# First-batch projection reworked so its PSUM accumulators no longer stay in the attention score pool

A Trainium2 kernel in Tile, reviewed for correctness before it was run.

## The reference

~~~python
import numpy as np
import jax
import jax.numpy as jnp
def _softmax(x, axis=-1):
    return jax.nn.softmax(x, axis=axis)
def _gelu(x):
    return jax.nn.gelu(x, approximate=True)
def _silu(x):
    return jax.nn.silu(x)
def _sigmoid(x):
    return jax.nn.sigmoid(x)
def _layernorm(x, axis=-1, eps=1e-05):
    m = jnp.mean(x, axis=axis, keepdims=True)
    v = jnp.var(x, axis=axis, keepdims=True)
    return (x - m) / jnp.sqrt(v + eps)
def _scatter_add(tgt, idx, src, axis=0):
    return tgt.at[idx].add(src)
def _segment_sum(src, seg, n):
    return jax.ops.segment_sum(src, seg, n)
kernel_name = 'mk_flamingo_gated_d1_seqx_r4_439fe1'
def setup_inputs(seed: int=0):
    np.random.seed(seed)
    _w = jnp.asarray
    def _rec_inputs():
        import jax
        import jax.numpy as jnp
        _rk = jax.random.key(seed)
        x = -0.0002928 + 1 * jax.random.normal(jax.random.fold_in(_rk, 1), (8, 256, 512), jnp.float32)
        _lenS = 256 - jax.random.randint(jax.random.fold_in(_rk, 7), (8,), 0, max(1, 256 // 4) + 1, jnp.int32)
        _lenS2 = 256 - jax.random.randint(jax.random.fold_in(_rk, 8), (8,), 0, max(1, 256 // 4) + 1, jnp.int32)
        _ctx_2048P = jax.random.normal(jax.random.fold_in(_rk, 11), (8, 16, 512), jnp.float32)
        _ctx_2048c = jax.random.dirichlet(jax.random.fold_in(_rk, 511), 0.3 * jnp.ones((16,), jnp.float32), (8, 256))
        _ctx_2048t = jnp.einsum('bsk,bkd->bsd', _ctx_2048c, _ctx_2048P)
        _ctx_2048t = _ctx_2048t * jax.lax.rsqrt(jnp.mean(jnp.square(_ctx_2048t)) + 1e-12) * 0.953939
        ctx_2048 = -1.39393e-06 + 0.999914 * (_ctx_2048t + 0.3 * jax.random.normal(jax.random.fold_in(_rk, 611), (8, 256, 512), jnp.float32))
        _g = jax.random.normal(jax.random.fold_in(_rk, 9001), (2, 1), jnp.float32)
        _g = jnp.sign(_g) * jnp.maximum(jnp.abs(_g), 1.0) + (_g == 0) * 1.0
        g_xattn = _g[0]
        g_ffn = _g[1]
        return (x, ctx_2048, g_xattn, g_ffn)
    x, ctx_2048, g_xattn, g_ffn = _rec_inputs()
    def _L0_xattn_setup():
        import jax, jax.numpy as jnp
        import numpy as np
        HID = 512
        H = 32
        HK = 8
        G = H // HK
        D = HID // H
        T = 256
        W_ATT = 64
        W_SSM = 64
        def _heads(x, n):
            B, Tt, _ = x.shape
            return x.reshape(B, Tt, n, D).transpose(0, 2, 1, 3)
        def _attend(q, k, v):
            pos = jnp.arange(T)
            rel = pos[None, :] - pos[:, None]
            slopes = jnp.power(2.0, -8.0 * jnp.arange(H, dtype=jnp.float32) / H)
            alibi = slopes[:, None, None] * rel.astype(jnp.float32)
            bias = jnp.concatenate([alibi, alibi], axis=-1)
            delta = -rel
            ssm_mask = (delta >= 0) & (delta < W_SSM)
            att_mask = (delta >= 0) & (delta < W_ATT)
            mask = jnp.concatenate([ssm_mask, att_mask], axis=-1)
            scores = jnp.einsum('bhqd,bhkd->bhqk', q, k) / np.sqrt(D).astype(np.float32)
            scores = scores + bias[None]
            scores = jnp.where(mask[None, None], scores, -jnp.inf)
            wei = jax.nn.softmax(scores, axis=-1)
            return jnp.einsum('bhqk,bhkd->bhqd', wei, v)
        key = jax.random.key(seed)
        ks = jax.random.split(key, 8)
        s = lambda fan_in: 1.0 / np.sqrt(fan_in)
        return {'hidden_states': jax.random.normal(ks[0], (2, T, HID), jnp.float32), 'ssm_states': jax.random.normal(ks[1], (2, T, HID), jnp.float32), 'Wq': jax.random.normal(ks[2], (2 * HID, HID), jnp.float32) * s(2 * HID), 'Wk': jax.random.normal(ks[3], (HID, HK * D), jnp.float32) * s(HID), 'Wv': jax.random.normal(ks[4], (HID, HK * D), jnp.float32) * s(HID), 'Wsk': jax.random.normal(ks[5], (HID, HK * D), jnp.float32) * s(HID), 'Wsv': jax.random.normal(ks[6], (HID, HK * D), jnp.float32) * s(HID), 'Wo': jax.random.normal(ks[7], (HID, HID), jnp.float32) * s(HID)}
    _L0_xattn_all = _L0_xattn_setup()
    _L0_xattn_in = {k: v for k, v in _L0_xattn_all.items() if k in ('Wq', 'Wk', 'Wv', 'Wsk', 'Wsv', 'Wo')}
    del _L0_xattn_all
    def _L0_ffn_setup():
        import jax, jax.numpy as jnp
        import numpy as np
        H = 512
        I = 256
        K = 8
        E = 128
        TOPK = 4
        EPS = 1e-08
        key = jax.random.key(seed)
        ks = jax.random.split(key, 10)
        s = 0.02
        return {'x': jax.random.normal(ks[0], (4, 512, H), jnp.float32), 'w_router': jax.random.normal(ks[1], (H, E), jnp.float32) * s, 'w_gate': jax.random.normal(ks[2], (H, K * I), jnp.float32) * s, 'w_up': jax.random.normal(ks[3], (H, K * I), jnp.float32) * s, 'w_down': jax.random.normal(ks[4], (I, H), jnp.float32) * s, 'amplitudes': jax.random.normal(ks[5], (E, K, 2), jnp.float32) * 0.1, 'expert_scale': jnp.ones((E,), jnp.float32), 'shared_w_gate': jax.random.normal(ks[6], (H, 2 * I), jnp.float32) * s, 'shared_w_up': jax.random.normal(ks[7], (H, 2 * I), jnp.float32) * s, 'shared_w_down': jax.random.normal(ks[8], (2 * I, H), jnp.float32) * s}
    _L0_ffn_all = _L0_ffn_setup()
    _L0_ffn_in = {k: v for k, v in _L0_ffn_all.items() if k in ('w_router', 'w_gate', 'w_up', 'w_down', 'amplitudes', 'expert_scale', 'shared_w_gate', 'shared_w_up', 'shared_w_down')}
    del _L0_ffn_all
    return {'x': x, 'ctx_2048': ctx_2048, 'g_xattn': g_xattn, 'g_ffn': g_ffn, 'L0_xattn_Wq': _L0_xattn_in['Wq'], 'L0_xattn_Wk': _L0_xattn_in['Wk'], 'L0_xattn_Wv': _L0_xattn_in['Wv'], 'L0_xattn_Wsk': _L0_xattn_in['Wsk'], 'L0_xattn_Wsv': _L0_xattn_in['Wsv'], 'L0_xattn_Wo': _L0_xattn_in['Wo'], 'L0_ffn_w_router': _L0_ffn_in['w_router'], 'L0_ffn_w_gate': _L0_ffn_in['w_gate'], 'L0_ffn_w_up': _L0_ffn_in['w_up'], 'L0_ffn_w_down': _L0_ffn_in['w_down'], 'L0_ffn_amplitudes': _L0_ffn_in['amplitudes'], 'L0_ffn_expert_scale': _L0_ffn_in['expert_scale'], 'L0_ffn_shared_w_gate': _L0_ffn_in['shared_w_gate'], 'L0_ffn_shared_w_up': _L0_ffn_in['shared_w_up'], 'L0_ffn_shared_w_down': _L0_ffn_in['shared_w_down']}
def reference(x, ctx_2048, g_xattn, g_ffn, L0_xattn_Wq, L0_xattn_Wk, L0_xattn_Wv, L0_xattn_Wsk, L0_xattn_Wsv, L0_xattn_Wo, L0_ffn_w_router, L0_ffn_w_gate, L0_ffn_w_up, L0_ffn_w_down, L0_ffn_amplitudes, L0_ffn_expert_scale, L0_ffn_shared_w_gate, L0_ffn_shared_w_up, L0_ffn_shared_w_down):
    import jax
    import jax.numpy as jnp
    def _L0_xattn_ref(hidden_states, ssm_states, Wq, Wk, Wv, Wsk, Wsv, Wo):
        import jax, jax.numpy as jnp
        import numpy as np
        HID = 512
        H = 32
        HK = 8
        G = H // HK
        D = HID // H
        T = 256
        W_ATT = 64
        W_SSM = 64
        def _heads(x, n):
            B, Tt, _ = x.shape
            return x.reshape(B, Tt, n, D).transpose(0, 2, 1, 3)
        def _attend(q, k, v):
            pos = jnp.arange(T)
            rel = pos[None, :] - pos[:, None]
            slopes = jnp.power(2.0, -8.0 * jnp.arange(H, dtype=jnp.float32) / H)
            alibi = slopes[:, None, None] * rel.astype(jnp.float32)
            bias = jnp.concatenate([alibi, alibi], axis=-1)
            delta = -rel
            ssm_mask = (delta >= 0) & (delta < W_SSM)
            att_mask = (delta >= 0) & (delta < W_ATT)
            mask = jnp.concatenate([ssm_mask, att_mask], axis=-1)
            scores = jnp.einsum('bhqd,bhkd->bhqk', q, k) / np.sqrt(D).astype(np.float32)
            scores = scores + bias[None]
            scores = jnp.where(mask[None, None], scores, -jnp.inf)
            wei = jax.nn.softmax(scores, axis=-1)
            return jnp.einsum('bhqk,bhkd->bhqd', wei, v)
        B = hidden_states.shape[0]
        q = _heads(jnp.concatenate([ssm_states, hidden_states], axis=-1) @ Wq, H)
        k = _heads(hidden_states @ Wk, HK)
        v = _heads(hidden_states @ Wv, HK)
        ssm_k = _heads(ssm_states @ Wsk, HK)
        ssm_v = _heads(ssm_states @ Wsv, HK)
        rep = lambda x: jnp.repeat(x, G, axis=1)
        kcat = jnp.concatenate([rep(ssm_k), rep(k)], axis=2)
        vcat = jnp.concatenate([rep(ssm_v), rep(v)], axis=2)
        o = _attend(q, kcat, vcat)
        o = o.transpose(0, 2, 1, 3).reshape(B, T, HID)
        return o @ Wo
    def _L0_ffn_ref(x, w_router, w_gate, w_up, w_down, amplitudes, expert_scale, shared_w_gate, shared_w_up, shared_w_down):
        import jax, jax.numpy as jnp
        import numpy as np
        H = 512
        I = 256
        K = 8
        E = 128
        TOPK = 4
        EPS = 1e-08
        B, S, _ = x.shape
        T = B * S
        xt = x.reshape(T, H)
        probs = jax.nn.softmax(xt @ w_router, axis=-1)
        topk_p, topk_idx = jax.lax.top_k(probs, TOPK)
        topk_w = topk_p / (jnp.sum(topk_p, axis=-1, keepdims=True) + EPS)
        gate = (xt @ w_gate).reshape(T, K, I)
        up = (xt @ w_up).reshape(T, K, I)
        basis = jax.nn.silu(gate) * up
        p = amplitudes[..., 0] ** 2 + amplitudes[..., 1] ** 2
        mix = p / (jnp.sum(p, axis=-1, keepdims=True) + EPS)
        mix_sel = mix[topk_idx]
        mixed = jnp.einsum('tek,tki->tei', mix_sel, basis)
        down = jnp.einsum('tei,ih->teh', mixed, w_down)
        coeff = topk_w * expert_scale[topk_idx]
        out = jnp.einsum('teh,te->th', down, coeff)
        shared = jax.nn.silu(xt @ shared_w_gate) * (xt @ shared_w_up) @ shared_w_down
        out = out + shared
        return out.reshape(B, S, H)
    x = x + jnp.tanh(g_xattn[0]) * _L0_xattn_ref(_layernorm(x, axis=-1), ctx_2048, L0_xattn_Wq, L0_xattn_Wk, L0_xattn_Wv, L0_xattn_Wsk, L0_xattn_Wsv, L0_xattn_Wo)
    x = x + jnp.tanh(g_ffn[0]) * _L0_ffn_ref(_layernorm(x, axis=-1), L0_ffn_w_router, L0_ffn_w_gate, L0_ffn_w_up, L0_ffn_w_down, L0_ffn_amplitudes, L0_ffn_expert_scale, L0_ffn_shared_w_gate, L0_ffn_shared_w_up, L0_ffn_shared_w_down)
    return x
_drawn_inputs = setup_inputs
def setup_inputs(seed=0):
    import zlib
    import numpy as np
    out = dict(_drawn_inputs(seed))
    spreads = {'L0_ffn_expert_scale': (1.0, 0.6)}
    factors = {'L0_ffn_w_router': 8.0,
     'L0_ffn_w_gate': 4.714,
     'L0_ffn_w_up': 4.611,
     'L0_ffn_w_down': 4.605,
     'L0_ffn_amplitudes': 8.0,
     'L0_ffn_shared_w_gate': 2.822,
     'L0_ffn_shared_w_up': 2.763,
     'L0_ffn_shared_w_down': 2.768}
    for name, (base, spread) in spreads.items():
        noise = np.random.default_rng([zlib.crc32(name.encode()), seed]).standard_normal(out[name].shape)
        drawn = base * np.exp(spread * noise) if base else spread * noise
        out[name] = jnp.asarray(drawn.astype(out[name].dtype))
    for name, factor in factors.items():
        out[name] = (out[name] * factor).astype(out[name].dtype)
    return out
~~~

## The kernel before

This version deadlocked:

~~~text
DeadlockException: Deadlock detected!
Tile sc_0_0_3_300 (needed by I-304, InstMatmult from kernel.py::448) is waiting for a slot of tag 'sc' of pool 'ps_sc' (bufs=4); all of that tag's slots are held by pk_0_225, sc_0_0_0_297, sc_0_0_1_298, sc_0_0_2_299.
If the tiles on a line above must be live at the same time, raise bufs= for their tag or give some of them another tag.
  line 973, in kernel: with tile.TileContext(nc) as tc:
~~~

~~~python
from contextlib import ExitStack
from itertools import chain
import concourse.bass as bass
import concourse.tile as tile
from concourse import mybir
from concourse._compat import with_exitstack
from concourse.masks import make_identity
F32 = mybir.dt.float32
I32 = mybir.dt.int32
AF = mybir.ActivationFunctionType
ALU = mybir.AluOpType
AX = mybir.AxisListType
P = 128
B, T, HID = 8, 256, 512
NT = T // P
NC = HID // P
H, HK, D = 32, 8, 16
G = H // HK
NPAIR = HK // 2
Q = 32
NB = T // Q
NW = 3
WIN = 64
COLS = 2 * NW * Q
NK, I = 8, 256
E, TOPK = 128, 4
SI = 512
NSI = SI // P
LN_EPS, EPS = 1e-5, 1e-8
MASKED = 1e32
@with_exitstack
def gated_block(
    ctx: ExitStack,
    tc: tile.TileContext,
    x: bass.AP,
    context_t: bass.AP,
    g_xattn: bass.AP,
    g_ffn: bass.AP,
    wq: bass.AP,
    wk: bass.AP,
    wv: bass.AP,
    wsk: bass.AP,
    wsv: bass.AP,
    wo: bass.AP,
    w_router: bass.AP,
    w_gate: bass.AP,
    w_up: bass.AP,
    w_down: bass.AP,
    amplitudes: bass.AP,
    expert_scale: bass.AP,
    sw_gate: bass.AP,
    sw_up: bass.AP,
    sw_down: bass.AP,
    out: bass.AP,
):
    nc = tc.nc
    const = ctx.enter_context(tc.tile_pool(name="const", bufs=1))
    one = ctx.enter_context(tc.tile_pool(name="one", bufs=1))
    two = ctx.enter_context(tc.tile_pool(name="two", bufs=2))
    three = ctx.enter_context(tc.tile_pool(name="three", bufs=3))
    four = ctx.enter_context(tc.tile_pool(name="four", bufs=4))
    small = ctx.enter_context(tc.tile_pool(name="small", bufs=4))
    PS = bass.MemoryType.PSUM
    ps_sc = ctx.enter_context(tc.tile_pool(name="ps_sc", bufs=4, space=PS))
    ps_one = ctx.enter_context(tc.tile_pool(name="ps_one", bufs=1, space=PS))
    ps_gu = ctx.enter_context(tc.tile_pool(name="ps_gu", bufs=1, space=PS))
    sums = ctx.enter_context(
        tc.tile_pool(name="sums", bufs=1, space=bass.MemoryType.DRAM)
    )
    turns = [0]
    def next_bank(name):
        turns[0] += 1
        return ps_gu.tile([P, 2, T], F32, tag=f"gu{turns[0] % 3}", name=name)
    queue = []
    given = [-1.0]
    now = [0.0]
    GAP = 0.007
    def hold():
        me = object()
        queue.append(me)
        while queue[0] is not me or now[0] < given[0] + GAP:
            yield 0.4
    def give():
        queue.pop(0)
        given[0] = now[0]
    loaded = {}
    def load(b):
        xt = three.tile([P, NT, HID], F32, tag="x", name=f"x_{b}")
        nc.sync.dma_start(xt, x[b].rearrange("(t p) d -> p t d", p=P))
        return xt
    def load_context(b):
        ctT = one.tile([P, NC, T], F32, tag="sT" if b == 1 else "ctT", name=f"ctT_{b}")
        nc.sync.dma_start(ctT, context_t[b].rearrange("(c p) t -> p c t", p=P))
        return ctT
    def weight(src, rows, cols, name, eng):
        t = const.tile([P, rows // P, cols], F32, tag=name, name=name)
        eng.dma_start(t, src.rearrange("(c p) n -> p c n", p=P))
        return t
    x_0 = three.tile([P, NT, HID], F32, tag="x", name="x_0")
    ctT_0 = load_context(0)
    wsk_sb = weight(wsk, HID, HK * D, "wsk", nc.scalar)
    for t in range(NT):
        nc.sync.dma_start(x_0[:, t, :], x[0, t * P : (t + 1) * P, :])
    loaded[0] = x_0, ctT_0
    wq_sb = const.tile([P, 2 * NC, HID], F32, tag="wq", name="wq")
    for half, eng in enumerate((nc.scalar, nc.sync)):
        if half:
            wk_sb = weight(wk, HID, HK * D, "wk", nc.scalar)
        eng.dma_start(
            wq_sb[:, half * NC : (half + 1) * NC, :],
            wq[half * HID : (half + 1) * HID].rearrange("(c p) n -> p c n", p=P),
        )
    wsv_sb = weight(wsv, HID, HK * D, "wsv", nc.scalar)
    wv_sb = weight(wv, HID, HK * D, "wv", nc.sync)
    loaded[1] = load(1), load_context(1)
    ident = const.tile([P, P], F32, tag="ident", name="ident")
    make_identity(nc, ident)
    neghalf = const.tile([P, NT], F32, tag="neghalf", name="neghalf")
    nc.gpsimd.memset(neghalf, -0.5)
    def norm(xt, tiles, name):
        n = len(tiles)
        stats = small.tile([P, NT, 6], F32, tag="stats", name=f"st_{name}")
        mv = small.tile([P, NT, 2], F32, tag="mv", name=f"mv_{name}")
        for j, t in enumerate(tiles):
            nc.vector.bn_stats(stats[:, j, :], xt[:, t, :])
            nc.vector.bn_aggr(mv[:, j, :], stats[:, j, :])
        veps = small.tile([P, NT], F32, tag="veps", name=f"ve_{name}")
        nc.vector.tensor_scalar(veps[:, :n], mv[:, :n, 1], LN_EPS, None, op0=ALU.add)
        rstd = small.tile([P, NT], F32, tag="rstd", name=f"rs_{name}")
        nc.gpsimd.tensor_tensor(rstd[:, :n], veps[:, :n], neghalf[:, :n], ALU.pow)
        def normed():
            xns = []
            for j, t in enumerate(tiles):
                xn = two.tile([P, HID], F32, tag="xn", name=f"xn_{name}_{t}")
                nc.vector.tensor_scalar(
                    xn, xt[:, t, :], mv[:, j, 0:1], rstd[:, j : j + 1],
                    op0=ALU.subtract, op1=ALU.mult,
                )
                xns.append(xn)
            return xns
        return normed
    def transposed(dst, src, t, name, bank):
        pt = bank([P, NC, P], f"tr_{name}_{t}")
        for c in range(NC):
            nc.tensor.transpose(pt[:, c, :], src[:, c * P : (c + 1) * P], ident)
        return lambda: nc.scalar.copy(dst[:, :, t * P : (t + 1) * P], pt)
    first_normed = [norm(loaded[0][0], [t], f"a0_{t}")()[0] for t in range(NT)]
    rows_i = const.tile([P, 1], I32, tag="rows_i", name="rows_i")
    nc.gpsimd.iota(rows_i, pattern=[[0, 1]], base=0, channel_multiplier=1)
    odd_i = const.tile([P, 1], I32, tag="odd_i", name="odd_i")
    nc.vector.tensor_scalar(
        odd_i, rows_i, D, D.bit_length() - 1, op0=ALU.bitwise_and, op1=ALU.logical_shift_right
    )
    kmask = const.tile([P, 2], F32, tag="kmask", name="kmask")
    nc.vector.tensor_copy(kmask[:, 1:2], odd_i)
    nc.vector.tensor_scalar(
        kmask[:, 0:1], kmask[:, 1:2], -1.0, 1.0, op0=ALU.mult, op1=ALU.add
    )
    dist = three.tile([P, NPAIR, COLS], F32, tag="pr", name="dist")[:, 0, : NW * Q]
    slope = const.tile([P, 1], F32, tag="slope", name="slope")
    for g in range(G):
        d = dist[g * Q : (g + 1) * Q, :]
        nc.gpsimd.iota(
            d, pattern=[[-1, NW * Q]], base=WIN, channel_multiplier=1,
            allow_small_or_imprecise_dtypes=True,
        )
        nc.gpsimd.affine_select(
            out=d, in_=d, compare_op=ALU.is_ge, fill=MASKED, base=WIN,
            pattern=[[-1, NW * Q]], channel_multiplier=1,
        )
        nc.gpsimd.affine_select(
            out=d, in_=d, compare_op=ALU.is_ge, fill=MASKED, base=-1,
            pattern=[[1, NW * Q]], channel_multiplier=-1,
        )
        nc.gpsimd.memset(slope[g * Q : (g + 1) * Q, :], 2.0 ** (-8.0 * g / H))
    nbias = const.tile([P, HK, NW * Q], F32, tag="nbias", name="nbias")
    for kv in range(HK):
        nc.gpsimd.tensor_scalar(
            nbias[:, kv], dist, slope, 2.0 ** (-8.0 * G * kv / H), op0=ALU.mult, op1=ALU.mult
        )
    vpad = const.tile([P, NT * 2, (2 * HK + 1) * D], F32, tag="vpad", name="vpad")
    nc.gpsimd.memset(vpad.rearrange("p a n -> p (a n)"), 0.0)
    vbd = const.tile([P, P // Q, NT * 2, HK, 2 * D], F32, tag="vbd", name="vbd")
    gates = const.tile([P, 2], F32, tag="gates", name="gates")
    tg = const.tile([P, 2], F32, tag="tg", name="tg")
    wo_sb = const.tile([P, 2, 2, HID], F32, tag="wo", name="wo")
    mix = const.tile([E, NK], F32, tag="mix", name="mix")
    later = {}
    def other_weights():
        nc.sync.dma_start(gates[:, 0:1], g_xattn.partition_broadcast(P))
        nc.sync.dma_start(gates[:, 1:2], g_ffn.partition_broadcast(P))
        wo_v = wo.rearrange("(c kg r) n -> c r kg n", c=4, kg=4)
        for c in range(4):
            nc.sync.dma_start(
                wo_sb[c * 32 : (c + 1) * 32].rearrange("r kh gp n -> r (kh gp) n"), wo_v[c]
            )
        amp = const.tile([E, NK, 2], F32, tag="amp", name="amp")
        nc.sync.dma_start(amp, amplitudes)
        escale = const.tile([E, 1], F32, tag="escale", name="escale")
        nc.sync.dma_start(escale, expert_scale.rearrange("(e o) -> e o", o=1))
        later["wr"] = weight(w_router, HID, E, "wr", nc.sync)
        return amp, escale
    def feed_forward_weights():
        for i in range(2):
            for g in range(1, 5):
                load_gu(i, g)
        later["wd"] = weight(w_down, I, HID, "wd", nc.sync)
        later["sd"] = weight(sw_down[SI // 2 :], SI // 2, HID, "sd", nc.sync)
    def coefficients(amp, escale):
        nc.scalar.activation(tg, gates, AF.Tanh)
        psq = const.tile([E, NK, 2], F32, tag="psq", name="psq")
        nc.gpsimd.tensor_tensor(psq, amp, amp, ALU.mult)
        nc.gpsimd.tensor_tensor(mix, psq[:, :, 0], psq[:, :, 1], ALU.add)
        msum = const.tile([E, 1], F32, tag="msum", name="msum")
        nc.vector.tensor_reduce(msum, mix, AX.X, ALU.add)
        nc.vector.tensor_scalar(msum, msum, EPS, None, op0=ALU.add)
        mrec = const.tile([E, 1], F32, tag="mrec", name="mrec")
        nc.vector.reciprocal(mrec, msum)
        nc.vector.tensor_scalar(mix, mix, mrec, escale, op0=ALU.mult, op1=ALU.mult)
        nc.vector.tensor_scalar(mix, mix, 0.5, None, op0=ALU.mult)
    wgu = {}
    PIECES = NK + 2
    HALF = HID // 2
    scratch = {
        (k, g): sums.tile(
            [P, 1 if g == 3 else 2, 2, I], F32, tag=f"s{k}_{g}", name=f"s{k}_{g}"
        )
        for k in range(NK)
        for g in range(1, 5)
    }
    def load_gu(i, g):
        b, k = divmod(i, PIECES)
        if b >= B or (k >= NK and g > 2):
            return
        t = two.tile(
            [P, 1 if g == 3 else 2, 2, I], F32, tag=f"w{g}", name=f"w{g}_{i}"
        )
        wgu[i, g] = t
        if k >= NK:
            src = (sw_gate if g == 1 else sw_up)[:, (k - NK) * I : (k - NK + 1) * I]
            nc.sync.dma_start(
                t.rearrange("p a c n -> p (a c) n"), src.rearrange("(c p) n -> p c n", p=P)
            )
        elif b == 0:
            src = (w_gate, w_gate, w_up, w_up)[g - 1]
            rows = slice(HALF, HID) if g in (2, 4) else slice(0, HALF)
            nc.sync.dma_start(
                t[:, 0], src[rows, k * I : (k + 1) * I].rearrange("(c p) n -> p c n", p=P)
            )
        else:
            nc.sync.dma_start(t, scratch[k, g])
    def load_down(b, ic):
        wgu[b, "sd", ic] = t = two.tile([P, 1, 2, I], F32, tag="w3", name=f"sd_{b}_{ic}")
        nc.sync.dma_start(
            t.rearrange("p a c n -> p (a c n)"), sw_down[ic * P : (ic + 1) * P, :]
        )
    def after(i, g):
        b, k = divmod(i, PIECES)
        if g < 3:
            load_gu(i + 2, g)
        elif k < NK - 2:
            load_gu(i + 2, g)
        elif g == 3:
            load_down(b, k - (NK - 2))
        else:
            load_gu((b + 1) * PIECES + k - NK + 2, g)
    AFTER, BEFORE = 1.8, 0.8
    projected = {}
    def project_first():
        xt, ctT = loaded[0]
        xnT = two.tile([P, NC, T], F32, tag="xo", name="xnT_0")
        kT = two.tile([P, 2, 2, T], F32, tag="kT", name="kT_0")
        qT = two.tile([P, NB, G, Q], F32, tag="qT", name="qT_0")
        tiles = [slice(t * P, (t + 1) * P) for t in range(NT)]
        def bank(name, shape):
            flat = ps_sc.tile([P, 512], F32, tag="sc", name=name)
            return flat.rearrange("p (a n) -> p a n", a=shape) if shape else flat
        def keys(s, cols):
            w_sb, src = ((wsk_sb, ctT), (wk_sb, xnT))[s]
            for c in range(NC):
                nc.tensor.matmul(
                    pk[:, s, cols], lhsT=w_sb[:, c, :], rhs=src[:, c, cols],
                    start=(c == 0), stop=(c == NC - 1),
                )
        def put_keys(s, cols):
            for par in range(2):
                nc.scalar.activation(
                    kT[:, par, s, cols], pk[:, s, cols], AF.Copy, scale=kmask[:, par : par + 1]
                )
        def queries(pq, g, cols, cs):
            for c in cs:
                nc.tensor.matmul(
                    pq, lhsT=wq_sb[:, c, g * P : (g + 1) * P],
                    rhs=(ctT if c < NC else xnT)[:, c % NC, cols],
                    start=(c == 0), stop=(c == 2 * NC - 1),
                )
        def put_queries(pq, g, t):
            blocks = slice(t * NB // NT, (t + 1) * NB // NT)
            nc.scalar.activation(
                qT[:, blocks, g, :], pq.rearrange("p (b q) -> p b q", q=Q), AF.Copy, scale=-0.25
            )
        pk = bank("pk_0", 2)
        keys(0, slice(0, T))
        pqs = [next_bank(f"pq_0_{g}")[:, 0, :P] for g in range(G - 1)]
        pqs.append(ps_one.tile([P, P], F32, tag="one", name="pq_0_3"))
        for g in range(G):
            queries(pqs[g], g, tiles[0], range(NC))
        put_keys(0, slice(0, T))
        transposed(xnT, first_normed[0], 0, "x0", lambda shape, name: bank(name, NC))()
        keys(1, tiles[0])
        for g in range(G):
            queries(pqs[g], g, tiles[0], range(NC, 2 * NC))
        put_keys(1, tiles[0])
        for g in range(G):
            put_queries(pqs[g], g, 0)
        projected[0] = kT, qT
        yield
        evict = transposed(xnT, first_normed[1], 1, "x0", lambda shape, name: bank(name, NC))
        yield
        evict()
        keys(1, tiles[1])
        yield
        put_keys(1, tiles[1])
        pv = next_bank("pv_0").rearrange("p t (s n) -> p t s n", s=2)
        for t in range(NT):
            for s, (w_sb, src) in enumerate(((wsv_sb, ctT), (wv_sb, xnT))):
                for c in range(NC):
                    nc.tensor.matmul(
                        pv[:, t, s, :], lhsT=src[:, c, tiles[t]], rhs=w_sb[:, c, :],
                        start=(c == 0), stop=(c == NC - 1),
                    )
            yield
        put_values(pv)
        for g in range(G):
            pq = next_bank(f"pq_0_{g}_1")[:, 0, :P]
            queries(pq, g, tiles[1], range(2 * NC))
            yield
            put_queries(pq, g, 1)
    def put_values(pv):
        nc.scalar.copy(
            vpad[:, :, D:].rearrange("p a (k r) -> p a k r", r=2 * D)[:, :, :, :D],
            pv.rearrange("p t s (k d) -> p (t s) k d", d=D),
        )
    def project(b):
        def own():
            if b > 1:
                yield from hold()
        def bank(shape, name):
            if b > 1:
                return ps_one.tile(shape, F32, tag="one", name=name)
            flat = next_bank(name).rearrange("p a n -> p (a n)")
            if len(shape) == 2:
                return flat[:, : shape[1]]
            if len(shape) == 3:
                return flat.rearrange("p (a n) -> p a n", a=shape[1])
            return flat.rearrange("p (a b n) -> p a b n", a=shape[1], b=shape[2])
        def free():
            if b > 1:
                give()
        if b > 1:
            while b > 2 and b - 3 not in stored:
                yield 0.5
            loaded[b] = load(b), load_context(b)
            yield 16.0
        xt, ctT = loaded[b]
        normed = norm(xt, range(NT), f"a{b}")
        yield 3.0
        xns = normed()
        yield 3.0
        xnT = two.tile([P, NC, T], F32, tag="xo", name=f"xnT_{b}")
        for t in range(NT):
            yield from own()
            evict = transposed(xnT, xns[t], t, f"x{b}", bank)
            yield AFTER
            evict()
            free()
            yield BEFORE
        kT = two.tile([P, 2, 2, T], F32, tag="kT", name=f"kT_{b}")
        yield from own()
        pk = bank([P, 2, T], f"pk_{b}")
        for s, (w_sb, src) in enumerate(((wsk_sb, ctT), (wk_sb, xnT))):
            for c in range(NC):
                nc.tensor.matmul(
                    pk[:, s, :], lhsT=w_sb[:, c, :], rhs=src[:, c, :],
                    start=(c == 0), stop=(c == NC - 1),
                )
            yield AFTER
        for par in range(2):
            for s in range(2):
                nc.scalar.activation(
                    kT[:, par, s, :], pk[:, s, :], AF.Copy, scale=kmask[:, par : par + 1],
                )
        free()
        yield BEFORE
        qT = two.tile([P, NB, G, Q], F32, tag="qT", name=f"qT_{b}")
        for g in range(G):
            yield from own()
            pq = bank([P, T], f"pq_{b}_{g}")
            for c in range(2 * NC):
                nc.tensor.matmul(
                    pq, lhsT=wq_sb[:, c, g * P : (g + 1) * P],
                    rhs=(ctT if c < NC else xnT)[:, c % NC, :],
                    start=(c == 0), stop=(c == 2 * NC - 1),
                )
                if c % NC == NC - 1:
                    yield AFTER
            nc.scalar.activation(
                qT[:, :, g, :], pq.rearrange("p (b q) -> p b q", q=Q), AF.Copy, scale=-0.25
            )
            free()
            yield BEFORE
        projected[b] = kT, qT
        yield from own()
        pv = bank([P, NT, 2, HK * D], f"pv_{b}")
        for t in range(NT):
            for s, (w_sb, src) in enumerate(((wsv_sb, ctT), (wv_sb, xnT))):
                for c in range(NC):
                    nc.tensor.matmul(
                        pv[:, t, s, :], lhsT=src[:, c, t * P : (t + 1) * P], rhs=w_sb[:, c, :],
                        start=(c == 0), stop=(c == NC - 1),
                    )
            yield AFTER
        put_values(pv)
        free()
        yield BEFORE
    def attention(b):
        kT, qT = projected.pop(b)
        oT = two.tile([P, 2, 2, T], F32, tag="xo", name=f"oT_{b}")
        groups = [
            (par, qb)
            for t in range(NT)
            for par in range(2)
            for qb in range(t * NB // NT, (t + 1) * NB // NT, 2)
        ]
        def seen(row, qb):
            return row.rearrange("p (s k) -> p s k", s=2)[:, :, max(0, NW - 1 - qb) * Q :]
        def score(i):
            par, qb0 = groups[i]
            scs = [
                ps_sc.tile([P, 2 * COLS + P], F32, tag="sc", name=f"sc_{b}_{i}_{p}")
                for p in range(NPAIR)
            ]
            for j in range(2):
                qb = qb0 + j
                first = max(0, qb - NW + 1)
                for p in range(NPAIR):
                    rows = slice(32 * p, 32 * (p + 1))
                    nc.tensor.matmul(
                        seen(scs[p][:, j * COLS : (j + 1) * COLS], qb),
                        lhsT=qT[rows, qb].rearrange("p g q -> p (g q)"),
                        rhs=kT[rows, par, :, first * Q : (qb + 1) * Q],
                        start=True, stop=True,
                    )
            return scs
        def soften(i, j, p, scs, pr, nmax, den):
            par, qb0 = groups[i]
            part = seen(pr[:, p, :], qb0 + j)
            n = part.shape[2]
            bias = nbias[:, 2 * p + par, NW * Q - n :]
            nc.vector.tensor_tensor_reduce(
                out=part, in0=seen(scs[p][:, j * COLS : (j + 1) * COLS], qb0 + j),
                in1=bass.AP(
                    tensor=bias.tensor, offset=bias.offset,
                    ap=[list(bias.ap[0]), [0, 2], [1, n]],
                ),
                scale=1.0, scalar=3.0e38, op0=ALU.add, op1=ALU.min,
                accum_out=nmax[:, p : p + 1],
            )
            exps.append((part, nmax[:, p : p + 1], den[:, p : p + 1]))
        def exponentials():
            for part, nmax, den in exps:
                nc.scalar.activation(
                    part, part, AF.Exp, bias=nmax, scale=-1.0, accum_out=den
                )
            exps.clear()
        exps = []
        def divide(i, j, pr, den):
            rden = small.tile([P, NPAIR], F32, tag="rden", name=f"rd_{b}_{i}_{j}")
            nc.vector.reciprocal(rden, den)
            for p in range(NPAIR):
                part = seen(pr[:, p, :], groups[i][1] + j)
                nc.gpsimd.tensor_scalar(
                    part, part, rden[:, p : p + 1], 1.0, op0=ALU.mult, op1=ALU.mult
                )
        def turn(u, pr, pt):
            qb = groups[u // 2][1] + u % 2
            lo = max(0, NW - 1 - qb) * Q
            nc.vector.transpose(
                pt[:, u % 4].rearrange("p c (s k) -> p (c s) k", s=2)[:, :, lo:],
                pr.rearrange("p c (s k) -> p (c s) k", s=2)[:, :, lo:],
            )
        def values(m, s, pt, scs):
            par, qb0 = groups[2 * m]
            kbs = range(max(0, qb0 - NW + 1), qb0 + P // Q)
            for kb in kbs:
                lo, hi = max(kb, qb0) - qb0, min(kb + NW - qb0, P // Q)
                for c in range(NPAIR):
                    for gp in range(2):
                        rows = slice(64 * gp, 64 * (gp + 1))
                        col = (s * NW + NW - 1 - qb0 - lo + kb) * Q
                        at = pt[rows, lo, c, col : col + Q]
                        moving = bass.AP(
                            tensor=at.tensor, offset=at.offset,
                            ap=[list(at.ap[0]), [NPAIR * COLS - Q, hi - lo], [1, Q]],
                        )
                        nc.tensor.matmul(
                            scs[gp][
                                32 * c : 32 * (c + 1), 2 * COLS + lo * Q : 2 * COLS + hi * Q
                            ],
                            lhsT=vbd[
                                rows, kb % (P // Q), kb // (P // Q) * 2 + s, 2 * c + par, :
                            ],
                            rhs=moving,
                            start=(kb == kbs[0] and s == 0),
                            stop=(kb == kbs[-1] and s == 1),
                            skip_group_check=True,
                        )
        def take(m, scs):
            par, qb0 = groups[2 * m]
            for gp in range(2):
                nc.scalar.copy(
                    oT[:, gp, par, qb0 * Q : qb0 * Q + P], scs[gp][:, 2 * COLS :]
                )
        n = len(groups)
        prs, dens, pts = {}, {}, {}
        for u in range(2 * n + 4):
            i, j = divmod(u, 2)
            if u == (1 if b > 0 else 2):
                for qd in range(P // Q):
                    for g in range(G):
                        at = D * (1 - g % 2)
                        nc.sync.dma_start(
                            vbd[g * Q : (g + 1) * Q, qd].rearrange("p a k r -> p a (k r)"),
                            vpad[qd * Q : (qd + 1) * Q, :, at : at + 2 * HK * D],
                        )
            m = i // 2 - 1 if i >= 3 and i % 2 else None
            if j == 0:
                if i < n:
                    scs = score(i)
                elif m is not None:
                    scs = [
                        ps_sc.tile([P, 2 * COLS + P], F32, tag="sc", name=f"sc_{b}_{i}_{p}")
                        for p in range(2)
                    ]
            if m is not None:
                values(m, j, pts[m], scs)
            exponentials()
            if i < n:
                prs[u] = three.tile([P, NPAIR, COLS], F32, tag="pr", name=f"pr_{b}_{u}")
                nmax = small.tile([P, NPAIR], F32, tag="nmax", name=f"nm_{b}_{u}")
                dens[u] = small.tile([P, NPAIR], F32, tag="den", name=f"dn_{b}_{u}")
            yield 1.0
            for step, ps in enumerate(((0,), (1,), (2, 3))):
                exponentials()
                for p in ps:
                    if i < n:
                        soften(i, j, p, scs, prs[u], nmax, dens[u])
                if step == (0 if b > 0 else 1) and 0 <= u - 1 < 2 * n:
                    divide((u - 1) // 2, (u - 1) % 2, prs[u - 1], dens.pop(u - 1))
                if step == (1 if b > 0 else 2) and 0 <= u - 2 < 2 * n:
                    k = (u - 2) // 4
                    if (u - 2) % 4 == 0:
                        pts[k] = two.tile(
                            [P, P // Q, NPAIR, COLS], F32, tag="pt", name=f"pt_{b}_{k}"
                        )
                    turn(u - 2, prs.pop(u - 2), pts[k])
                if step == 1 and j == 1 and m is not None:
                    take(m, scs)
                    if m == n // 4 - 1:
                        start(tail(b, 0, oT), 0.30, total=37.0)
                if u < 2 * n + 2:
                    yield 1.0 if i < n else 0.8
        start(tail(b, 1, oT), 0.31 if b > 0 else 0.18, total=37.0)
        yield 0.1
    hTs, coef, turned = {}, {}, set()
    sides = {}
    def token_sums(b, hT):
        sT = one.tile([P, NC, T], F32, tag="sT", name=f"sT_{b}").rearrange(
            "p s (c n) -> p s c n", n=P
        )
        a11, a12 = hT[:, : NC // 2, :P], hT[:, NC // 2 :, :P]
        a21, a22 = hT[:, : NC // 2, P:], hT[:, NC // 2 :, P:]
        nc.vector.tensor_add(sT[:, 0], a21, a22)
        nc.vector.tensor_sub(sT[:, 1], sT[:, 0], a11)
        nc.vector.tensor_sub(sT[:, 2], a11, a21)
        nc.vector.tensor_sub(sT[:, 3], a12, sT[:, 1])
        return sT
    def tail(b, t, oT):
        def bank(shape, name):
            return ps_one.tile(shape, F32, tag="one", name=name)
        n = f"{b}_{t}"
        xt, _ = loaded[b]
        yield 2.0
        while t > 0 and (b, t - 1) not in turned:
            yield 0.4
        yield from hold()
        po = bank([P, HID], f"po_{n}")
        for ch in range(4):
            nc.tensor.matmul(
                po, lhsT=oT[:, ch // 2, ch % 2, t * P : (t + 1) * P],
                rhs=wo_sb[:, ch % 2, ch // 2, :], start=(ch == 0), stop=(ch == 3),
            )
        yield 4.5
        nc.vector.scalar_tensor_tensor(
            out=xt[:, t, :], in0=po, scalar=tg[:, 0:1], in1=xt[:, t, :],
            op0=ALU.mult, op1=ALU.add,
        )
        give()
        normed = norm(xt, [t], f"f{b}")
        yield 2.5
        (xn,) = normed()
        yield 3.0
        if t == 0:
            hTs[b] = two.tile([P, NC, T], F32, tag="hT", name=f"hT_{b}")
        hT = hTs[b]
        yield from hold()
        evict = transposed(hT, xn, t, f"f{b}", bank)
        yield 2.5
        evict()
        give()
        yield 2.5
        turned.add((b, t))
        if t == NT - 1:
            sides[b] = token_sums(b, hT)
        yield from hold()
        pl = bank([P, E], f"pl_{n}")
        for c in range(NC):
            nc.tensor.matmul(
                pl, lhsT=hT[:, c, t * P : (t + 1) * P], rhs=later["wr"][:, c, :],
                start=(c == 0), stop=(c == NC - 1),
            )
        yield 3.5
        nmax = small.tile([P, 1], F32, tag="rnm", name=f"rnm_{n}")
        nc.vector.tensor_reduce(nmax, pl, AX.X, ALU.max, negate=True)
        prob = one.tile([P, E + 4], F32, tag="prob", name=f"prob_{n}")
        nc.gpsimd.memset(prob[:, E:], -1.0)
        den = small.tile([P, 1], F32, tag="rdn", name=f"rdn_{n}")
        nc.scalar.activation(prob[:, :E], pl, AF.Exp, bias=nmax, scale=1.0, accum_out=den)
        give()
        yield 2.5
        rden = small.tile([P, 1], F32, tag="rrd", name=f"rrd_{n}")
        nc.vector.reciprocal(rden, den)
        nc.vector.tensor_scalar(prob[:, :E], prob[:, :E], rden, None, op0=ALU.mult)
        top = small.tile([P, 8], F32, tag="top", name=f"top_{n}")
        nc.vector.max(out=top, in_=prob[:, :E])
        tsum = small.tile([P, 1], F32, tag="tsum", name=f"tsum_{n}")
        nc.vector.tensor_reduce(tsum, top[:, :TOPK], AX.X, ALU.add)
        nc.vector.memset(top[:, TOPK:], -1.0)
        rest = one.tile([P, E + 4], F32, tag="rest", name=f"rest_{n}")
        nc.vector.match_replace(out=rest, in_to_replace=top, in_values=prob, imm_value=0.0)
        sel = rest[:, :E]
        nc.vector.tensor_sub(sel, prob[:, :E], sel)
        nc.vector.tensor_scalar(tsum, tsum, EPS, None, op0=ALU.add)
        rts = small.tile([P, 1], F32, tag="rts", name=f"rts_{n}")
        nc.vector.reciprocal(rts, tsum)
        yield 4.0
        yield from hold()
        pst = bank([P, P], f"pst_{n}")
        nc.tensor.transpose(pst, sel, ident)
        yield 2.5
        selT = one.tile([P, P], F32, tag="selT", name=f"selT_{n}")
        nc.scalar.copy(selT, pst)
        give()
        yield 1.5
        yield from hold()
        pc = bank([P, NK], f"pc_{n}")
        nc.tensor.matmul(pc, lhsT=selT, rhs=mix, start=True, stop=True)
        yield 2.5
        cf = small.tile([P, NK], F32, tag="cf", name=f"cf_{n}")
        nc.vector.tensor_scalar(cf, pc, rts, None, op0=ALU.mult)
        give()
        coef[b, t] = cf
        yield 0.0
    stored = set()
    def tanh(gate, name):
        th = four.tile([P, I], F32, tag="th", name=name)
        nc.scalar.activation(th, gate, AF.Tanh, scale=0.5)
        return th
    def silu2(th, gate):
        nc.vector.scalar_tensor_tensor(
            out=th, in0=th, scalar=1.0, in1=gate, op0=ALU.add, op1=ALU.mult
        )
    def feed_forward(b):
        while b > 0 and b - 1 not in stored:
            yield 0.2
        while b not in sides:
            yield 0.2
        hT = hTs[b]
        xt, _ = loaded[b]
        mixed = [one.tile([P, I], F32, tag=f"mixed{t}", name=f"mixed_{b}_{t}") for t in range(NT)]
        ths = {}
        def sub(k, which):
            w = [wgu[k, g] for g in range(1, 5)]
            if which == 1:
                nc.vector.tensor_sub(w[0][:, 1], w[2][:, 0], w[0][:, 0])
            elif which == 3:
                nc.vector.tensor_sub(w[2][:, 0], w[3][:, 0], w[2][:, 0])
            else:
                nc.gpsimd.tensor_sub(w[1][:, 1], w[3][:, 0], w[0][:, 1])
                nc.gpsimd.tensor_sub(w[3][:, 1], w[1][:, 0], w[1][:, 1])
        def keep(k, *groups):
            for g in groups:
                nc.sync.dma_start(scratch[k, g], wgu[k, g])
        sT = sides.pop(b)
        lower, upper = range(NC // 2), range(NC // 2, NC)
        sides_of = {
            1: [hT[:, c, :P] for c in lower],
            2: [hT[:, c, :P] for c in upper],
            3: [sT[:, 3, c, :] for c in lower],
            4: [hT[:, c, P:] for c in upper],
            5: [sT[:, 0, c, :] for c in lower],
            6: [sT[:, 1, c, :] for c in lower],
            7: [sT[:, 2, c, :] for c in lower],
        }
        weights_of = {1: (1, 0), 5: (1, 1), 2: (2, 0), 6: (2, 1), 7: (3, 0), 3: (4, 0), 4: (4, 1)}
        def block(k, m, dst, first=False):
            g, j = weights_of[m]
            w = wgu[b * PIECES + k, g]
            for c in range(NC // 2):
                nc.tensor.matmul(
                    dst, lhsT=sides_of[m][c], rhs=w[:, j, c, :],
                    start=(first and c == 0), stop=(c == NC // 2 - 1), skip_group_check=True,
                )
        odd, even, tiles = {}, {}, {}
        def tmp(pool, tag, k):
            t = tiles[tag, k] = pool.tile([P, I], F32, tag=tag, name=f"{tag}_{b}_{k}")
            return t
        def one_and_five(k):
            odd[k] = next_bank(f"m15_{b}_{k}")
            block(k, 1, odd[k][:, 0, :], first=True)
            block(k, 5, odd[k][:, 1, :])
            after(b * PIECES + k, 1)
        def keep_one_and_five(k):
            nc.scalar.copy(tmp(two, "u", k), odd[k][:, 0, :])
            nc.scalar.copy(tmp(two, "m5", k), odd[k][:, 1, :])
        def seven_and_six(k):
            even[k] = next_bank(f"m76_{b}_{k}")
            block(k, 7, even[k][:, 0, :], first=True)
            block(k, 6, even[k][:, 1, :])
            after(b * PIECES + k, 3)
        def keep_seven(k):
            u, m7 = tiles["u", k], tmp(two, "m7", k)
            nc.scalar.copy(m7, even[k][:, 0, :])
            yield 0.6
            nc.vector.tensor_add(u, u, even[k][:, 1, :])
            nc.gpsimd.tensor_add(m7, m7, u)
            nc.gpsimd.tensor_add(m7, m7, tiles.pop(("m5", k)))
        def two_and_three(k):
            block(k, 2, odd[k][:, 0, :])
            block(k, 3, odd[k][:, 1, :])
            after(b * PIECES + k, 2)
        def first_tile(k):
            bank = odd.pop(k)
            nc.vector.tensor_add(tmp(one, "up0", k), tiles["u", k], bank[:, 1, :])
            th = tanh(bank[:, 0, :], f"th_{b}_0_{k}")
            yield 0.6
            silu2(th, bank[:, 0, :])
            ths[k, 0] = th
        def four(k):
            block(k, 4, even[k][:, 0, :])
            after(b * PIECES + k, 4)
        def second_gate(k):
            gate = tmp(one, "gate1", k)
            nc.vector.tensor_add(gate, tiles.pop(("u", k)), even.pop(k)[:, 0, :])
            yield 0.5
            th = tanh(gate, f"th_{b}_1_{k}")
            yield 0.6
            silu2(th, gate)
            ths[k, 1] = th
        def mix_product(k, t):
            th, up = ths.pop((k, t)), tiles.pop(("m7" if t else "up0", k))
            nc.vector.scalar_tensor_tensor(
                out=th if k else mixed[t], in0=th, scalar=coef[b, t][:, k : k + 1], in1=up,
                op0=ALU.mult, op1=ALU.mult,
            )
            if k:
                nc.gpsimd.tensor_add(mixed[t], mixed[t], th)
        first = b == 0
        if first:
            for which in (1, 3, 2):
                sub(0, which)
            keep(0, 1)
        for k in range(NK):
            more = first and k + 1 < NK
            one_and_five(k)
            if first:
                keep(k, 3)
            if k:
                yield from first_tile(k - 1)
            yield 1.13 if k else 1.73
            if k:
                four(k - 1)
            keep_one_and_five(k)
            if k:
                mix_product(k - 1, 0)
                yield 0.86
            if first:
                keep(k, 2)
            seven_and_six(k)
            if k:
                yield from second_gate(k - 1)
            if more:
                sub(k + 1, 1)
            yield 0.63 if k else 1.73
            if first:
                keep(k, 4)
            two_and_three(k)
            if k:
                mix_product(k - 1, 1)
            yield from keep_seven(k)
            if more:
                sub(k + 1, 3)
                sub(k + 1, 2)
            yield 1.13
            if more:
                keep(k + 1, 1)
        i = b * PIECES + NK
        shT = one.tile([P, NSI, T], F32, tag="shT", name=f"shT_{b}")
        def act(ic, pg):
            th = tanh(pg[:, 0, :], f"sth_{b}_{ic}")
            yield 0.7
            silu2(th, pg[:, 0, :])
            nc.vector.scalar_tensor_tensor(
                out=shT[:, ic, :], in0=th, scalar=0.5, in1=pg[:, 1, :],
                op0=ALU.mult, op1=ALU.mult,
            )
        last = None
        for ic in range(NSI):
            pg = next_bank(f"ps_{b}_{ic}")
            for j in range(2):
                w = wgu[i + ic // 2, j + 1].rearrange("p a c n -> p (a c) n")
                for c in range(NC):
                    nc.tensor.matmul(
                        pg[:, j, :], lhsT=w[:, c, ic % 2 * P : (ic % 2 + 1) * P],
                        rhs=hT[:, c, :], start=(c == 0), stop=(c == NC - 1),
                    )
                if ic == 0:
                    if j == 0:
                        yield from first_tile(NK - 1)
                        yield 1.13
                        four(NK - 1)
                        mix_product(NK - 1, 0)
                        yield 0.86
                    else:
                        yield from second_gate(NK - 1)
                        yield 0.63
            if ic % 2:
                for g in range(1, 3):
                    after(i + ic // 2, g)
            cost = 3.46 if ic > 0 else 0.0
            if last is not None:
                yield from act(*last)
                cost -= 0.7
            last = ic, pg
            if ic == 1:
                mix_product(NK - 1, 1)
            yield cost
            if ic == 2:
                pm = next_bank(f"pm_{b}").rearrange("p t (j n) -> p t j n", j=2)
                for t in range(NT):
                    for j in range(2):
                        nc.tensor.transpose(
                            pm[:, t, j, :], mixed[t][:, j * P : (j + 1) * P], ident
                        )
        mT = one.tile([P, NT, 2, P], F32, tag="mT", name=f"mT_{b}")
        nc.scalar.copy(mT, pm)
        late = act(*last)
        down = [wgu[b, "sd", ic].rearrange("p a c n -> p (a c n)") for ic in range(NSI // 2)]
        down += [later["sd"][:, ic, :] for ic in range(NSI // 2)]
        pds = []
        for t in range(NT):
            po = next_bank(f"pd_{b}_{t}").rearrange("p a n -> p (a n)")
            pds.append(po)
            for ic in range(NSI // 2):
                nc.tensor.matmul(
                    po, lhsT=shT[:, ic, t * P : (t + 1) * P], rhs=down[ic],
                    start=(ic == 0), stop=False,
                )
        for k in range(2):
            load_gu((b + 1) * PIECES + k, 3)
        cost = 3.46
        for step in late:
            yield step
            cost -= step
        yield cost
        for t, po in enumerate(pds):
            inner = [(mT[:, t, j, :], later["wd"][:, j, :]) for j in range(2)]
            inner += [
                (shT[:, ic, t * P : (t + 1) * P], down[ic]) for ic in range(NSI // 2, NSI)
            ]
            for j, (lhsT, rhs) in enumerate(inner):
                nc.tensor.matmul(po, lhsT=lhsT, rhs=rhs, start=False, stop=(j == len(inner) - 1))
            yield 3.46
            nc.vector.scalar_tensor_tensor(
                out=xt[:, t, :], in0=po, scalar=tg[:, 1:2], in1=xt[:, t, :],
                op0=ALU.mult, op1=ALU.add,
            )
            nc.sync.dma_start(out[b, t * P : (t + 1) * P, :], xt[:, t, :])
        stored.add(b)
    EARLY, FIRST = -0.2, -0.15
    active = []
    def start(gen, length, at=None, total=8.0):
        active.append([now[0] if at is None else at, gen, length / total])
    def run(until):
        while active:
            item = min(active, key=lambda a: a[0])
            if item[0] >= until:
                return
            now[0] = item[0]
            cost = next(item[1], None)
            if cost is None:
                active.remove(item)
            else:
                item[0] += cost * item[2]
    with tc.manual_schedule():
        chunks = chain(project_first(), project(1))
        next(chunks)
        coef_in = other_weights()
        for k, _ in enumerate(attention(0)):
            now[0] = FIRST - 0.01 * (72 - k)
            slot, at = divmod(k, 4)
            if at in (0, 2) if slot < 3 else at in (1, 3):
                next(chunks, None)
            if k == 16:
                feed_forward_weights()
            if k == 24:
                coefficients(*coef_in)
            if at % 2 == 0 and active:
                next(active[0][1], None)
        for _ in chunks:
            pass
        now[0] = FIRST
        for b in range(B):
            if b + 1 < B:
                at = b + (EARLY if b > 0 else FIRST)
                run(at)
                start(attention(b + 1), 0.86, at=at, total=74.1)
            at = float(b) if b > 0 else FIRST
            run(at)
            while b == 0 and b not in sides:
                at += 0.01
                run(at)
            now[0] = at
            start(feed_forward(b), b + 1.0 - now[0], total=73.2)
            if b + 2 < B:
                start(project(b + 2), 0.62, at=b + 0.01, total=60.0)
        run(float(B + 1))
_INS = [
    "x", "ctx_2048", "g_xattn", "g_ffn",
    "L0_xattn_Wq", "L0_xattn_Wk", "L0_xattn_Wv", "L0_xattn_Wsk", "L0_xattn_Wsv", "L0_xattn_Wo",
    "L0_ffn_w_router", "L0_ffn_w_gate", "L0_ffn_w_up", "L0_ffn_w_down",
    "L0_ffn_amplitudes", "L0_ffn_expert_scale",
    "L0_ffn_shared_w_gate", "L0_ffn_shared_w_up", "L0_ffn_shared_w_down",
]
def kernel(**inputs):
    import numpy as np
    import concourse.bacc as bacc
    from concourse.bass_utils import run_bass_kernel_spmd
    nc = bacc.Bacc("TRN2", target_bir_lowering=False, num_devices=1)
    arrays, args = {}, []
    for name in _INS:
        a = np.asarray(inputs[name])
        if name == "L0_xattn_Wq":
            a = a.reshape(-1, HK, G, D).transpose(0, 2, 1, 3).reshape(a.shape)
        if name == "ctx_2048":
            a = a.transpose(0, 2, 1)
        a = np.ascontiguousarray(a)
        arrays[f"in_{name}"] = a
        args.append(
            nc.dram_tensor(f"in_{name}", a.shape, mybir.dt.from_np(a.dtype), kind="ExternalInput").ap()
        )
    args.append(nc.dram_tensor("out_0", (B, T, HID), F32, kind="ExternalOutput").ap())
    with tile.TileContext(nc) as tc:
        gated_block(tc, *args)
    r = run_bass_kernel_spmd(nc, [arrays], core_ids=[0])
    return r.results[0]["out_0"]
~~~

## The change

The first batch's projection is split by token tile so that attention on batch 0 can begin before the second tile is projected. Its key accumulator stayed in a score bank across that start, and the four score tiles of the first group could not all get a slot. The change keeps only work that completes before the first `yield` in `ps_sc`. The second tile's transpose and keys go to the rotating `ps_gu` banks, with the key accumulator passed explicitly to `keys` and `put_keys`.

~~~diff
--- before.py
+++ after.py
@@ -271,19 +271,19 @@
         xnT = two.tile([P, NC, T], F32, tag="xo", name="xnT_0")
         kT = two.tile([P, 2, 2, T], F32, tag="kT", name="kT_0")
         qT = two.tile([P, NB, G, Q], F32, tag="qT", name="qT_0")
         tiles = [slice(t * P, (t + 1) * P) for t in range(NT)]
-        def bank(name, shape):
-            flat = ps_sc.tile([P, 512], F32, tag="sc", name=name)
-            return flat.rearrange("p (a n) -> p a n", a=shape) if shape else flat
-        def keys(s, cols):
+        def early(name, parts):
+            bank = ps_sc.tile([P, 512], F32, tag="sc", name=name)
+            return bank.rearrange("p (a n) -> p a n", a=parts)
+        def keys(pk, s, cols):
             w_sb, src = ((wsk_sb, ctT), (wk_sb, xnT))[s]
             for c in range(NC):
                 nc.tensor.matmul(
                     pk[:, s, cols], lhsT=w_sb[:, c, :], rhs=src[:, c, cols],
                     start=(c == 0), stop=(c == NC - 1),
                 )
-        def put_keys(s, cols):
+        def put_keys(pk, s, cols):
             for par in range(2):
                 nc.scalar.activation(
                     kT[:, par, s, cols], pk[:, s, cols], AF.Copy, scale=kmask[:, par : par + 1]
                 )
@@ -298,30 +298,34 @@
             blocks = slice(t * NB // NT, (t + 1) * NB // NT)
             nc.scalar.activation(
                 qT[:, blocks, g, :], pq.rearrange("p (b q) -> p b q", q=Q), AF.Copy, scale=-0.25
             )
-        pk = bank("pk_0", 2)
-        keys(0, slice(0, T))
+        pk = early("pk_0", 2)
+        keys(pk, 0, slice(0, T))
         pqs = [next_bank(f"pq_0_{g}")[:, 0, :P] for g in range(G - 1)]
         pqs.append(ps_one.tile([P, P], F32, tag="one", name="pq_0_3"))
         for g in range(G):
             queries(pqs[g], g, tiles[0], range(NC))
-        put_keys(0, slice(0, T))
-        transposed(xnT, first_normed[0], 0, "x0", lambda shape, name: bank(name, NC))()
-        keys(1, tiles[0])
+        put_keys(pk, 0, slice(0, T))
+        transposed(xnT, first_normed[0], 0, "x0", lambda shape, name: early(name, NC))()
+        keys(pk, 1, tiles[0])
         for g in range(G):
             queries(pqs[g], g, tiles[0], range(NC, 2 * NC))
-        put_keys(1, tiles[0])
+        put_keys(pk, 1, tiles[0])
         for g in range(G):
             put_queries(pqs[g], g, 0)
         projected[0] = kT, qT
         yield
-        evict = transposed(xnT, first_normed[1], 1, "x0", lambda shape, name: bank(name, NC))
+        evict = transposed(
+            xnT, first_normed[1], 1, "x0",
+            lambda shape, name: next_bank(name).rearrange("p t (a n) -> p (t a) n", n=P),
+        )
         yield
         evict()
-        keys(1, tiles[1])
+        pk = next_bank("pk_0_1")
+        keys(pk, 1, tiles[1])
         yield
-        put_keys(1, tiles[1])
+        put_keys(pk, 1, tiles[1])
         pv = next_bank("pv_0").rearrange("p t (s n) -> p t s n", s=2)
         for t in range(NT):
             for s, (w_sb, src) in enumerate(((wsv_sb, ctT), (wv_sb, xnT))):
                 for c in range(NC):
~~~

## The check

The check is the build for the chip, then a run in the instruction-level simulator with its race detector on. The run must end, and the outputs must be finite and agree with the reference within bounds. The ways it can end:

A. it passes
B. a data race: two accesses to the same memory (SBUF, PSUM or DRAM) that nothing orders, a PSUM bank conflict among them
C. a semaphore race: a wait that different increments can meet, or an increment or clear that is not ordered with a wait and can change what the wait sees
D. deadlock or hang: instructions wait on each other for ever, whether the build finds the cycle, the simulator stops, or the run times out
E. NaN or inf turns up in an output or on the way
F. wrong values: finite, but they differ from the reference by more than the check allows
G. a read of memory that was never written or still holds another tile's data, or an access out of bounds
H. the build refuses the kernel: no space, an operand or instruction that the hardware rules do not allow, or a check of the builder such as low-precision accumulation
I. the chip stops the program with an error

## The review, before the run

**Score slots.** `pk_0` and the first transpose now live in `ps_sc`. Their last readers, `put_keys(pk, 1, tiles[0])` and the immediate evict call, both precede the first `yield`. `score(0)` therefore finds four releasable slots. Later groups reuse slots only after both units' `soften` calls, and odd groups from 3 on also after `take` at step 1 of the second unit. The reported cycle is gone.

**Rotating banks.** The turn counter gives:
- `pq_0_0..2`: gu1, gu2, gu0
- `tr_x0_1`: gu1
- `pk_0_1`: gu2
- `pv_0`: gu0
- second-tile queries: gu1, gu2, gu0, gu1

Each predecessor's evict is traced before its bank is rewritten. `pq_0_3` leaves `ps_one` before any tail exists. PSUM is 4 + 1 + 3 = 8 banks.

**Shapes and bits.** `"p t (a n) -> p (t a) n"` on `[P, 2, 256]` gives `[P, 4, 128]`, as `transposed` expects. `pk_0_1` writes and reads only `[:, 1, 128:256]`, so no unwritten PSUM is read. Key groups sharing a bank are opened one after another. The Trainium skill's PSUM page says a starting matmul clears written bits but not data, so the finished group survives.

**Keys and queries.** Groups 0 to 3 use query blocks 0 to 3 and key columns below 128, all written before the first `yield`. Group 4 starts at u=8, before k=32. Second-tile keys land at k=4, and the last second-tile queries at k=17. Safe.

**SBUF rotation.** `xo` is first written in the order `xnT_0`, `xnT_1` (k=23), `oT_0` (u=7). The last read of `xnT_0` is at k=15. `pr`, `pt`, `xn`, `kT` and `qT` also release in time. `ctT_1` shares tag `sT`, but the chunks are drained before `token_sums` for batch 0.

**Values: least trusted.** `put_values(pv)` fills `vpad`. Attention copies `vpad` into `vbd` under `if u == (1 if b > 0 else 2):`, and `values` reads `vbd`. Dependencies follow the traced order, so `put_values` must be traced before u=2 begins.

The yields of `project_first` come:
1. after `projected[0] = kT, qT`
2. after the second transpose
3. after the second-tile keys
4. after the value matmuls of t=0
5. after the value matmuls of t=1

`put_values` follows the fifth yield, so a sixth `next` is needed to reach it.

Attention yields four times per u, so the start of u=2 runs after body k=7 and before body k=8. By then `next(chunks)` has run once before the loop and at k=0, 2, 4 and 6. That is five calls, which stop exactly at the fifth yield. `put_values` is traced in body k=8, after the sixteen `vbd` copies.

Those copies therefore depend only on `nc.gpsimd.memset(vpad..., 0.0)`, and `put_values` waits for them as a later writer. The accesses are ordered, so this is not a race. The source holds zeros, so it is not an unwritten read either.

For batch 0 `vbd` is entirely zero. It is not refilled until `attention(1)`, so every `values(m, ...)` of batch 0 multiplies by zero, and `oT_0` is zero. The tail then adds `tg * 0` to x, so the attention branch disappears from the residual and from the feed-forward input.

The gate satisfies |g| ≥ 1, so |tanh| ≥ 0.76, and the missing term is of order a few tenths per element across one eighth of the output. That is far beyond rounding and fully finite. The diff leaves the yield count unchanged, and the deadlock would have hidden this ordering before.

Batches 1 to 7 are in order: `project(1)` is drained before `attention(1)`, and its `put_values` comes after the u=2 copies.

**Numerics elsewhere.** The masked softmax, layer norm and router code are untouched. No NaN path appears.

Chances: A 6%, B 2%, C 1%, D 5%, E 1%, F 81%, G 2%, H 1%, I 1%.

Forecast: F

## The result

The version gave wrong values.

~~~text
output 0 (8, 256, 512): relative error 1.670e-01 (under 2e-2 is asked for); farthest at (0, 201, 108): -7.023004055023193 for -16.452716827392578
~~~

## The repair

A later version passed the same check. Against the failing version:

~~~diff
--- before.py
+++ after.py
@@ -923,7 +923,7 @@
         for k, _ in enumerate(attention(0)):
             now[0] = FIRST - 0.01 * (72 - k)
             slot, at = divmod(k, 4)
-            if at in (0, 2) if slot < 3 else at in (1, 3):
+            if k < 4 or at in ((0, 2) if slot < 2 else (1, 3)):
                 next(chunks, None)
             if k == 16:
                 feed_forward_weights()
~~~

## Why

The fault is an order of tracing. The generator schedule in `with tc.manual_schedule():` interleaves `project_first()` with `attention(0)`, and it traces batch 0's values after the copies that are meant to carry them.

Two steps must come in this order. `put_values(pv)` writes batch 0's values into `vpad`. Then the `nc.sync.dma_start` loop under `if u == (1 if b > 0 else 2):` copies `vpad` into `vbd`, the stationary operand in `values`. For batch 0 this copy happens once.

**When the copies are traced.** Attention yields four times per `u` while `u < 2 * n + 2`. Trips k=0..7 of the driving loop therefore cover u=0 and u=1. The start of u=2, with the copies, runs between the body of k=7 and the body of k=8.

**When `put_values` is traced.** In `project_first` it follows the fifth `yield`, so the sixth `next` reaches it. The condition `at in (0, 2) if slot < 3 else at in (1, 3)` gives calls at k=0, 2, 4, 6, 8, 10 and then at odd k. With the call before the loop:
- first call, before the loop: ends at yield 1
- k=0: second-tile transpose, yield 2
- k=2: evict and second-tile keys, yield 3
- k=4: `put_keys` and value matmuls for t=0, yield 4
- k=6: value matmuls for t=1, yield 5
- k=8: `put_values`

The copies come first by one trip. Tile takes its dependencies from the traced order, so the copies depend only on the earlier `nc.gpsimd.memset(vpad.rearrange("p a n -> p (a n)"), 0.0)`, and `put_values` waits for the copies as a later writer. Every access is ordered and every byte is written, so neither a race nor an unwritten read is reported.

For batch 0 `vbd` is all zero, so `oT_0` is zero and the tail adds nothing to `xt`. The layer norm, router and feed-forward of batch 0 then work on the wrong input. `project(1)` later overwrites `vpad` with batch 1's values, so batch 0's are never used. The message fits: finite values, and the farthest element (0, 201, 108) in batch 0, with -7.02 for -16.45.

The change under review did not create this. It altered which PSUM banks the first batch uses and left the number and position of the yields alone. The previous version had the same order, but its deadlock stopped it first.

**The repair.** `k < 4 or ...` makes calls at k=0, 1, 2 and 3. With the call before the loop that is five, so the call at k=4 is the sixth and traces `put_values`. That is four trips before u=2, so the copies now read batch 0's values. This cures the cause.

Changing `slot < 3` to `slot < 2` moves the two calls of slot 2 from k=8, 10 to k=9, 11. By the count it plays no part in this ordering. `k < 4` without it was not run. Moving batch 0's copies to `u == 3` should also work by the count, since `values` first runs at u=6; not run.

The evidence does not give the error by batch. That batches 1 to 7 were right in the failing run is inferred: `for _ in chunks:` drains `project(1)` before `attention(1)` starts, and the repair, which passed, leaves the schedule of batches 2 to 7 as it was.

## On a chip

The same wrong result would be expected on a chip: the built program itself orders the copies of `vpad` before batch 0's values are written, so they read the memset zeros every time, with no error raised. This rests on the code; no chip run is shown.

## The review in hindsight

The review was right in letter and cause. The deciding step was counting `next(chunks)` calls against yields: "That is five calls, which stop exactly at the fifth yield", set beside the copies traced between k=7 and k=8. It then asked what the copies would read, found the memset, and `put_values` waiting for the copies as a later writer, and so closed off both the unwritten read and the race.

It also saw that the diff left the yield count unchanged and that the deadlock would have hidden this ordering before, although the diff draws the eye to PSUM banks.

One step was left out about the size. It put the missing attention term at "a few tenths per element", which nothing shown contradicts, and did not follow it through the feed-forward part, although it noted that the input there changes too. The farthest element was off by about 9.4. The forecast did not depend on this.

## What to carry to other kernels

When generators are interleaved by hand, count the yields of the producer against the steps of the consumer for every buffer that passes between them. A framework that takes dependencies from traced order will faithfully order a read before the write it was meant to follow. A buffer cleared in advance can hide the mistake from the unwritten-read check, and the order taken from the trace leaves no race to report; here it appeared only as wrong values. After a deadlock is cured, check the whole schedule again, since a version that deadlocks in the build has not run and has shown nothing about its values.
